# A change to a kernel

A Trainium2 kernel in raw Bass. Each change is traced through the code before it is run; then its result is given, and at the end why.

## The inputs

From the reference program:

~~~python
kernel_name = 'mk_conv_seq_d1_conv_nchw256_136b67'
_drawn_inputs = setup_inputs
def setup_inputs(seed: int = 0):
    np.random.seed(seed)
    _w = jnp.asarray
    def _rec_inputs():
        import jax
        import jax.numpy as jnp
        _gk = jax.random.key(seed)
        x = -0.0002928 + 1 * jax.random.normal(jax.random.fold_in(_gk, 1), (4, 256, 64, 64), jnp.float32)
        return x
    x = _rec_inputs()
    def _L0_conv_setup():
        import jax, jax.numpy as jnp
        import numpy as np
        B, C, H, W = (4, 256, 64, 64)
        CK = C // 8
        key = jax.random.key(seed)
        ks = jax.random.split(key, 9)
        s = 0.02
        return {'x': jax.random.normal(ks[0], (B, C, H, W), dtype=jnp.float32), 'Wq': jax.random.normal(ks[1], (CK, C), dtype=jnp.float32) * s, 'bq': jnp.zeros((CK,), dtype=jnp.float32), 'Wk': jax.random.normal(ks[2], (CK, C), dtype=jnp.float32) * s, 'bk': jnp.zeros((CK,), dtype=jnp.float32), 'Wv': jax.random.normal(ks[3], (C, C), dtype=jnp.float32) * s, 'bv': jnp.zeros((C,), dtype=jnp.float32), 'gamma': jnp.asarray(0.01, dtype=jnp.float32), 'Wf': jax.random.normal(ks[4], (C, 2 * C), dtype=jnp.float32) * s, 'bf': jnp.zeros((C,), dtype=jnp.float32)}
    _L0_conv_all = _L0_conv_setup()
    _L0_conv_in = {k: v for k, v in _L0_conv_all.items() if k in ('Wq', 'bq', 'Wk', 'bk', 'Wv', 'bv', 'gamma', 'Wf', 'bf', )}
    del _L0_conv_all
    return {
        "x": x,
        "L0_conv_Wq": _L0_conv_in["Wq"],
        "L0_conv_bq": _L0_conv_in["bq"],
        "L0_conv_Wk": _L0_conv_in["Wk"],
        "L0_conv_bk": _L0_conv_in["bk"],
        "L0_conv_Wv": _L0_conv_in["Wv"],
        "L0_conv_bv": _L0_conv_in["bv"],
        "L0_conv_gamma": _L0_conv_in["gamma"],
        "L0_conv_Wf": _L0_conv_in["Wf"],
        "L0_conv_bf": _L0_conv_in["bf"],
    }
def setup_inputs(seed=0):
    import zlib
    import numpy as np
    out = dict(_drawn_inputs(seed))
    spreads = {'L0_conv_bq': (0.0, 2.0),
     'L0_conv_bk': (0.0, 2.0),
     'L0_conv_bv': (0.0, 2.0),
     'L0_conv_bf': (0.0, 0.1)}
    factors = {'L0_conv_Wq': 25.934, 'L0_conv_Wk': 25.584, 'L0_conv_Wv': 25.517}
    for name, (base, spread) in spreads.items():
        noise = np.random.default_rng([zlib.crc32(name.encode()), seed]).standard_normal(out[name].shape)
        drawn = base * np.exp(spread * noise) if base else spread * noise
        out[name] = jnp.asarray(drawn.astype(out[name].dtype))
    for name, factor in factors.items():
        out[name] = (out[name] * factor).astype(out[name].dtype)
    return out
~~~

## The kernel

This version passes the check below. Parts that the changes do not touch are left out, as marked.

~~~python
import concourse.bass as bass
from concourse import mybir
from contextlib import ExitStack
F32 = mybir.dt.float32
F32R = mybir.dt.float32r
ALU = mybir.AluOpType
ACT = mybir.ActivationFunctionType
AX_X = mybir.AxisListType.X
P = 128
W = 512
def attention_conv(nc, x, wkqT, wv, wf1T, wf2T, vectors, out):
    IMAGES, C_IN, N = x.shape
    CK = wkqT.shape[1] // 2
    VECTORS = vectors.shape[1]
    KT = C_IN // P
    CHUNKS = N // W
    JT = N // P
    JC = W // P
    I = 256
    BLOCKS = N // I
    IT = I // P
    JQ = 4
    QUADS = JT // JQ
    STEPS = BLOCKS * QUADS
    SLOTS = 12
    AHEAD = 12
    HALVES = 2 * STEPS
    BANKS = 4
    CV = C_IN + 2
    LATE = CHUNKS - 2
    OUTS = 3
    R3 = 3 * CK
    SQ = 32
    GROUPS = P // SQ
    CT = C_IN // SQ
    LANDED = 16 * GROUPS
    SCALE = float(CK) ** -0.5
    assert C_IN == KT * P == 2 * P and R3 == 96 and CHUNKS == 8 and BLOCKS == 16 and QUADS == 8 and OUTS == 3
    BETWEEN = {2: 8, 3: 9, 4: 10, 5: 11}
    MADE = {q: k for k, q in enumerate((0, 1, 8, 2, 9, 3, 10, 4, 11, 5, 6, 7))}
    USES = [len(range(r, BLOCKS, OUTS)) for r in range(OUTS)]
    x_v = x.rearrange("b (k p) n -> b p k n", p=P)
    out_v = out.rearrange("b (c q) n -> b q c n", q=SQ)
    conv_d = nc.dram_tensor("conv_d", (IMAGES, C_IN, N), F32, kind="Internal").ap()
    conv_v = conv_d.rearrange("b (k p) n -> b p k n", p=P)
    conv_q = conv_d.rearrange("b (c q) n -> b q c n", q=SQ)
    with ExitStack() as ctx:
        def sb(name, shape, dt):
            return ctx.enter_context(nc.sbuf_tensor(name, shape, dt))
        def sem(name):
            return ctx.enter_context(nc.semaphore(name))
        keys = sb("keys", [R3, N], F32R)
        queries = sb("queries", [R3, N], F32R)
        val_hi = sb("val_hi", [P, JT, CV], F32R)
        val_lo = sb("val_lo", [P, JT, C_IN], F32R)
        raw = sb("raw", [P, SLOTS, JQ, I], F32)
        hi = sb("hi", [P, 2, JQ * I], F32R)
        lo = sb("lo", [P, 2, JQ * I], F32R)
        xf = sb("xf", [P, 2, KT, W], F32)
# ... lines 60 to 64 left out
        top_m = sb("top_m", [P, OUTS, I], F32)
# ... lines 66 to 79 left out
        kq_rest = sb("kq_rest", [P, W], F32)
        q_raw = sb("q_raw", [P, W], F32)
        bkkqq = sb("bkkqq", [P, 1], F32)
        vec = sb("vec", [P, VECTORS], F32)
        bias = sb("bias", [P, KT], F32)
        bv_c, bf_c, gam = vec[:, 0:KT], vec[:, KT:2 * KT], vec[:, 2 * KT:2 * KT + 1]
# ... lines 86 to 91 left out
        ps_s = ctx.enter_context(nc.psum_tensor("ps_s", [P, BANKS, 2, I], F32))
        ps_p = ctx.enter_context(nc.psum_tensor("ps_p", [P, 2, W], F32))
        ps_o = ctx.enter_context(nc.psum_tensor("ps_o", [P, 2, W], F32))
        wkq_loaded, wvf_loaded, wf2_loaded = sem("wkq_loaded"), sem("wvf_loaded"), sem("wf2_loaded")
        vec_loaded = sem("vec_loaded")
        wkq_hi_done, wf2_hi_done, wvf_hi_done = sem("wkq_hi_done"), sem("wf2_hi_done"), sem("wvf_hi_done")
        wkq_split, wf2_split, wvf_split = sem("wkq_split"), sem("wf2_split"), sem("wvf_split")
        wvf_ready, id_zeroed, id_made, ones_done = sem("wvf_ready"), sem("id_zeroed"), sem("id_made"), sem("ones_done")
        x_loaded = [sem(f"x_loaded{i}") for i in range(2)]
        x_hi_done, x_split = sem("x_hi_done"), sem("x_split")
        kq_ready, bkq_spread = sem("kq_ready"), sem("bkq_spread")
        k_rest_done, q_rest_done, k_copied, q_copied = sem("k_rest_done"), sem("q_rest_done"), sem("k_copied"), sem("q_copied")
        q_raw_done, q_rounded = sem("q_raw_done"), sem("q_rounded")
        kq_seen, wkq_zeroed = sem("kq_seen"), sem("wkq_zeroed")
        k_hi_done, q_hi_done, k_out, q_out = sem("k_hi_done"), sem("q_hi_done"), sem("k_out"), sem("q_out")
        conv_ready, conv_done = sem("conv_ready"), sem("conv_done")
# ... lines 108 to 113 left out
        m_done, sub0_half, sub0_done, hi0_half = sem("m_done"), sem("sub0_half"), sem("sub0_done"), sem("hi0_half")
        sub_done, hi_done, p_done, lo_done, pv_done = (
            sem("sub_done"), sem("hi_done"), sem("p_done"), sem("lo_done"), sem("pv_done"))
# ... lines 117 to 121 left out
        def span(c):
            return slice(c * W, (c + 1) * W)
        def snap(eng, value):
            return value if isinstance(value, int) else eng.snap(value)
        def store_piece(queue, b, n, i, g):
            at = n * I + i * P + g * SQ
            queue.dma_start(out_v[bass.ds(b, 1), :, :, at:at + SQ].rearrange("b q c n -> q (b c) n"),
                            result[g * SQ:(g + 1) * SQ, n % OUTS, :, i * SQ:(i + 1) * SQ]).then_inc(
                                stored[n % OUTS], 16)
        def images(eng, project, attend, finish_last):
            def project_image(b, first):
                for c in range(CHUNKS):
                    project(b, c, first)
            def attend_image(b, last_image):
                attend(b, 0, 0, last_image)
                with eng.Fori(0, 4) as t:
                    for k in range(1, 4):
                        attend(b, t * 3 + k, k % 3, last_image)
                for n in range(13, BLOCKS):
                    attend(b, n, n % 3, last_image)
# ... lines 142 to 149 left out
        def _(sp):
            def load_x(b, c):
                sp.dma_start(xf[:, c % 2], x_v[bass.ds(b, 1), :, :, span(c)].rearrange(
                    "b p k n -> p (b k) n")).then_inc(x_loaded[c % 2], 16)
            def store_conv(b, c):
                for ot in range(KT):
                    sp.wait_ge(conv_done, b * (2 * CHUNKS) + (2 * c + ot + 1))
                    sp.dma_start(conv_v[bass.ds(b, 1), :, ot, span(c)].rearrange("b p n -> p (b n)"),
                                 conv_st[:, ot]).then_inc(conv_stored[ot], 16)
            def load_conv(b, n):
                sp.wait_ge(stored[n % OUTS], b * (LANDED * IT * USES[n % OUTS]) + LANDED * IT * (n // OUTS + 1))
                for i in range(IT):
                    for g in range(GROUPS):
                        at = n * I + i * P + g * SQ
                        sp.dma_start(result[g * SQ:(g + 1) * SQ, n % OUTS, :, i * SQ:(i + 1) * SQ], conv_q[
                            bass.ds(b, 1), :, :, at:at + SQ].rearrange(
                            "b q c n -> q (b c) n")).then_inc(conv_loaded[n % OUTS], 16)
            def store(b, n):
                sp.wait_ge(finished, b * BLOCKS + (n + 1))
                for i in range(IT):
                    for g in range(GROUPS):
                        store_piece(sp, b, n, i, g)
            def store_last(b, n):
                for i in range(IT):
                    sp.wait_ge(half_finished, i + 1)
                    for g in range(GROUPS if i == 0 else GROUPS // 2):
                        store_piece(sp, b, n, i, g)
            def project_image(b, first):
                for c in range(CHUNKS):
                    if c + 2 < CHUNKS and (c > 0 or first):
                        sp.wait_ge(x_split, b * CHUNKS + (c + 1))
                        load_x(b, c + 2)
                    store_conv(b, c)
# ... lines 183 to 200 left out
                        load_conv(b, n + OUTS)
            for i in range(OUTS):
                sp.sem_inc(stored[i], LANDED * IT)
            load_x(0, 0)
            sp.dma_start(vec[:], vectors).then_inc(vec_loaded, 16)
            sp.dma_start(wf2_raw, wf2T.rearrange("(k p) n -> p k n", p=P)).then_inc(wf2_loaded, 16)
            sp.dma_start(wv_raw, wv.rearrange("(k p) n -> p k n", p=P)).then_inc(wvf_loaded, 16)
            sp.dma_start(wf1_raw, wf1T.rearrange("(k p) n -> p k n", p=P)).then_inc(wvf_loaded, 16)
            load_x(0, 1)
            project_image(0, True)
# ... lines 211 to 217 left out
        def _(pe):
# ... lines 219 to 230 left out
            def warm_up():
                pe.wait_ge(id_made, 1)
                for _ in range(12):
                    nc.tensor.matmul(ps_s[:, 0, 0, 0:P], ident[:], ident[:], start=True, stop=True)
            def product3(dst, a_hi, a_lo, b_hi, b_lo, halfway=None, hi_first=False):
                terms = [(a, b, k) for k in range(KT) for a, b in ((a_hi, b_hi), (a_hi, b_lo), (a_lo, b_hi))]
                if hi_first:
                    terms = ([(a, b_hi, k) for k in range(KT) for a in (a_hi, a_lo)]
                             + [(a_hi, b_lo, k) for k in range(KT)])
                for i, (a, b, k) in enumerate(terms):
                    if i == (KT * 2 if hi_first else len(terms) // 2) and halfway:
                        halfway()
                    last = nc.tensor.matmul(dst, a(k), b(k), start=(i == 0), stop=(i == len(terms) - 1))
                return last
            def x_hi(c):
                return hi[:, c % 2].rearrange("p (k n) -> p k n", k=KT)
            def x_lo(c):
                return lo[:, c % 2].rearrange("p (k n) -> p k n", k=KT)
            def scores(base, made, jq, n):
                for half in range(2):
                    h = 2 * made + half
                    if h >= BANKS:
                        pe.wait_ge(max_done, base + (h - BANKS + 1))
                    for jl in range(2):
                        j = jq * JQ + 2 * half + jl
                        last = nc.tensor.matmul(ps_s[:, h % BANKS, jl], keys[:, j * P:(j + 1) * P],
                                                queries[:, bass.ds(n * I, I)], start=True, stop=True)
                    last.then_inc(s_ready, 1)
            def project(b, c, first):
                C = snap(pe, b * CHUNKS + c)
                start = first and c == 0
                finishing = not first and c == 0
                last_chunk = c == CHUNKS - 1
                def project_kq(c, C):
                    pe.wait_ge(x_hi_done, C + 1)
                    for k in range(KT):
                        nc.tensor.matmul(ps_p[:, 0], wkq_both[:, k].rearrange("p u r c -> p (u r c)"), x_hi(c)[:, k, :],
                                         start=(k == 0), stop=False)
                    pe.wait_ge(x_split, C + 1)
                    for k in range(KT):
                        last = nc.tensor.matmul(ps_p[:, 0], wkq_high[:, k].rearrange("p u r c -> p (u r c)"),
                                                x_lo(c)[:, k, :], start=False, stop=(k == KT - 1))
                    last.then_inc(kq_ready, 1)
                def convolve(dst, ot, halfway=None):
                    product3(dst, lambda k: wf2_hi[:, k, ot * P:(ot + 1) * P],
                             lambda k: wf2_lo[:, k, ot * P:(ot + 1) * P],
                             lambda k: x_hi(c)[:, k, :], lambda k: x_lo(c)[:, k, :], halfway).then_inc(conv_ready, 1)
                def project_values(j):
                    if j % 2 == 0:
                        pe.wait_ge(v_free, C * 2 + (j // 2 + 1))
                    last = product3(ps_o[:, j // 2, (j % 2) * C_IN:(j % 2 + 1) * C_IN],
                                    lambda k: x_hi(c)[:, k, j * P:(j + 1) * P], lambda k: x_lo(c)[:, k, j * P:(j + 1) * P],
                                    lambda k: wvf_hi[:, k], lambda k: wvf_lo[:, k])
                    if j % 2:
                        last.then_inc(v_ready, 1)
                def early_scores(q):
                    scores(b * HALVES, MADE[q], q % QUADS, q // QUADS)
                if last_chunk:
                    pe.wait_ge(k_out, C + 1)
                    pe.wait_ge(k_copied, C + 1)
                    early_scores(c)
                    for j in range(JC):
                        project_values(j)
                    pe.wait_ge(q_raw_done, b * (CHUNKS - LATE) + (CHUNKS - LATE))
                    convolve(ps_p[:, 0], 0)
                    pe.wait_ge(conv_done, C * 2)
# ... lines 297 to 341 left out
            def attend(b, n, r, last_image):
                B = snap(pe, b * BLOCKS + n)
                Q = snap(pe, B * QUADS)
                H = snap(pe, Q * 2)
# ... lines 346 to 360 left out
                def values(t, i, v, p, width, opens, closes, tiles=range(JQ)):
                    for jl in tiles:
                        j = t * JQ + jl
                        last = nc.tensor.matmul(ps_o[:, i, 0:width], p[:, t % 2, jl * I + i * P:jl * I + (i + 1) * P],
                                                v[:, j, 0:width], start=opens and jl == 0, stop=closes and jl == JQ - 1,
                                                skip_group_check=True)
                    return last
                def lead(t, i):
                    if t == 0:
                        pe.wait_ge(o_scaled, B * IT + (i + 1 - IT))
                    values(t, i, val_hi, hi, CV, t == 0, False)
                    values(t, i, val_lo, hi, C_IN, False, False)
                def trail(t, i):
                    last = values(t, i, val_hi, lo, CV, False, t == QUADS - 1)
                    if i == IT - 1:
                        last.then_inc(pv_done, 1)
                    elif t == QUADS - 1:
                        last.then_inc(o_half_ready, 1)
                def lead_first():
                    pe.wait_ge(hi0_half, b + 1)
                    for two in (range(0, 2), range(2, JQ)):
                        if two[0]:
                            pe.wait_ge(hi_done, Q + 1)
                        for i in range(IT):
                            if two[0] == 0:
                                pe.wait_ge(v_free, b * (2 * CHUNKS) + (2 * CHUNKS + 1 + i))
                            values(0, i, val_hi, hi, CV, True, False, two)
                            values(0, i, val_lo, hi, C_IN, False, False, two)
                for t in range(QUADS):
                    if first and t == 2:
                        pe.wait_ge(q_out, b * CHUNKS + CHUNKS)
                        pe.wait_ge(q_copied, b * CHUNKS + CHUNKS)
                    if first and t == 0:
                        scores_ahead(t)
# ... lines 395 to 421 left out
        def _(act):
# ... lines 423 to 425 left out
            act.wait_ge(wkq_loaded, 16)
            nc.scalar.activation(wkq_high[:, :, :, 0], wkq_pair, ACT.Copy).then_inc(wkq_hi_done, 1)
            nc.scalar.activation(wkq_both[:, :, :, 0], wkq_pair, ACT.Copy).then_inc(wkq_hi_done, 1)
            def split_x(b, c):
                act.wait_ge(x_loaded[c % 2], b * (8 * CHUNKS) + 16 * (c // 2 + 1))
                nc.scalar.activation(hi[:, c % 2], xf[:, c % 2].rearrange("p k n -> p (k n)"),
                                     ACT.Copy).then_inc(x_hi_done, 1)
            def keep_scores(base, made, slot, folded=False):
                for half in range(2):
                    act.wait_ge(max_done if folded else s_ready, base + (2 * made + half + 1))
                    nc.scalar.activation(raw[:, slot, 2 * half:2 * half + 2], ps_s[:, (2 * made + half) % BANKS],
                                         ACT.Copy).then_inc(raw_done, 1)
            def project(b, c, first):
                C = snap(act, b * CHUNKS + c)
# ... lines 440 to 442 left out
                def kq_hi(c, C):
                    act.wait_ge(kq_ready, C + 1)
                    nc.scalar.activation(keys[0:CK, span(c)], ps_p[0:CK, 0], ACT.Identity,
                                         bias=bkkqq[0:CK]).then_inc(k_hi_done, 1)
                    if c < LATE:
                        nc.scalar.activation(queries[2 * CK:R3, span(c)], ps_p[2 * CK:R3, 0], ACT.Identity,
                                             bias=bkkqq[2 * CK:R3]).then_inc(q_hi_done, 1)
                    else:
                        act.wait_ge(q_out, C)
                        nc.scalar.activation(q_raw[2 * CK:P], ps_p[2 * CK:P, 0], ACT.Identity,
                                             bias=bkkqq[2 * CK:P]).then_inc(q_raw_done, 1)
                def conv_out(src, ot, C=C):
                    act.wait_ge(conv_ready, C * 2 + (ot + 1))
                    if not start:
                        act.wait_ge(conv_stored[ot], C * 16)
                    nc.scalar.activation(conv_st[:, ot], src, ACT.Identity, bias=bias[:, ot:ot + 1]).then_inc(conv_done, 1)
                def values_out(h):
                    act.wait_ge(v_ready, C * 2 + (h + 1))
                    nc.scalar.activation(val_hi[:, c * JC + 2 * h:c * JC + 2 * h + 2, 0:C_IN],
                                         ps_o[:, h].rearrange("p (j c) -> p j c", j=2), ACT.Copy).then_inc(v_hi_done, 1)
                def early_scores(q):
                    keep_scores(b * HALVES, MADE[q], q, last_chunk)
                if last_chunk:
# ... lines 466 to 472 left out
                    nc.scalar.activation(hi[:, 0, 0:2 * I], raw[:, 0, 0:2].rearrange("p j i -> p (j i)"), ACT.Exp,
                                         scale=SCALE).then_inc(hi0_half, 1)
                    act.wait_ge(sub0_done, b + 1)
                    nc.scalar.activation(hi[:, 0, 2 * I:4 * I], raw[:, 0, 2:4].rearrange("p j i -> p (j i)"), ACT.Exp,
                                         scale=SCALE).then_inc(hi_done, 1)
                    act.wait_ge(conv_done, C * 2 + 2)
                    exponential(b * STEPS, 0, 0)
                    return
                if start:
                    split_x(0, 0)
                    act.wait_ge(wf2_loaded, 16)
                    nc.scalar.activation(wf2_hi[:], wf2_raw, ACT.Copy).then_inc(wf2_hi_done, 1)
                    act.wait_ge(vec_loaded, 16)
                    act.wait_ge(bkq_spread, 1)
                kq_hi(c, C)
                if start:
                    act.wait_ge(wvf_ready, 1)
                    nc.scalar.activation(wvf_hi[:], ps_o[:, :, 0:C_IN], ACT.Copy, scale=gam).then_inc(wvf_hi_done, 1)
                    act.wait_ge(wvf_split, 1)
                if finishing:
                    act.wait_ge(pv_done, b * STEPS)
                elif not start:
# ... lines 495 to 501 left out
                if c == CHUNKS - 2:
                    kq_hi(c + 1, C + 1)
                    early_scores(c)
                else:
                    conv_out(ps_p[:, 1], 1)
                    early_scores(c)
            def exponential_hi(t, slot):
                nc.scalar.activation(hi[:, t % 2], raw[:, slot].rearrange("p j i -> p (j i)"), ACT.Exp,
                                     scale=SCALE).then_inc(hi_done, 1)
            def exponential(Q, t, slot):
                if not (isinstance(Q, int) and Q + t == 0):
                    act.wait_ge(lo_done, Q + t)
                nc.scalar.activation(ps_p[:].rearrange("p h n -> p (h n)"), raw[:, slot].rearrange("p j i -> p (j i)"),
                                     ACT.Exp, scale=SCALE).then_inc(p_done, 1)
            def attend(b, n, r, last_image):
                B = snap(act, b * BLOCKS + n)
                Q = snap(act, B * QUADS)
                H = snap(act, Q * 2)
# ... lines 520 to 534 left out
            def finish_last(b):
                act.wait_ge(half_finished, IT)
                for g in range(GROUPS // 2, GROUPS):
                    store_piece(act, b - 1, BLOCKS - 1, IT - 1, g)
            images(act, project, attend, finish_last)
        @block.vector
        def _(dve):
# ... lines 542 to 546 left out
            def spread_bkq():
                dve.wait_ge(vec_loaded, 16)
                nc.vector.memset(bkkqq[R3:P], 0.0)
                nc.vector.tensor_copy(bkkqq[0:CK], bkq[0:CK])
                last = nc.vector.tensor_copy(bkkqq[2 * CK:R3], bkq[CK:2 * CK])
                last.then_inc(bkq_spread, 1)
            def setup_wf2():
                dve.wait_ge(wf2_hi_done, 1)
                nc.vector.tensor_tensor(wf2_lo[:], wf2_raw, wf2_hi[:].bitcast(F32), ALU.subtract).then_inc(wf2_split, 1)
            def setup_values():
                dve.wait_ge(wvf_hi_done, 1)
                nc.vector.scalar_tensor_tensor(wvf_lo[:], ps_o[:, :, 0:C_IN], gam, wvf_hi[:].bitcast(F32),
                                               ALU.mult, ALU.subtract)
                nc.vector.scalar_tensor_tensor(bias[:], ps_s[:, 0, 0:KT, 0], gam, bf_c, ALU.mult, ALU.add).then_inc(wvf_split, 1)
            dve.sem_inc(v_free, 2)
            def split_x(C, c):
                dve.wait_ge(x_hi_done, C + 1)
                nc.vector.tensor_tensor(lo[:, c % 2], xf[:, c % 2].rearrange("p k n -> p (k n)"), hi[:, c % 2].bitcast(F32),
                                        ALU.subtract).then_inc(x_split, 1)
            def fold_scores(base, made, old, new, halves=(0, 1), at_once=False):
                for half in halves:
                    h = 2 * made + half
                    scores = ps_s[:, (2 * made + half) % BANKS]
                    dve.wait_ge(s_ready if at_once else raw_done, base + (h + 1))
                    if half == 0 and old is None:
                        nc.vector.tensor_copy(top[:, new], scores).then_inc(max_done, 1)
                    else:
                        dve.wait_ge(max_done, base + h)
                        nc.vector.tensor_tensor(top[:, new], scores, top[:, new if half else old],
                                                ALU.max).then_inc(max_done, 1)
            def reduce_top(folded):
                dve.wait_ge(max_done, folded)
                nc.vector.tensor_tensor(top_j[:], top[:, 0, 0], top[:, 0, 1], ALU.max).then_inc(top_j_done, 1)
            def turn_top(B):
                dve.wait_ge(top_j_done, B + 1)
                nc.vector.transpose(top_turned[:], top_j[:]).then_inc(top_t_done, 1)
            def reduce_turned(B):
                dve.wait_ge(top_t_done, B + 1)
                nc.vector.tensor_reduce(top_group[:].unsqueeze(2), top_turned[:].rearrange("p (u k) -> p u k", k=32), AX_X,
                                        ALU.max).then_inc(top_group_done, 1)
            def top_across(B):
                dve.wait_ge(top_group_done, B + 1)
                nc.vector.tensor_copy(top_over[:], top_group[P // 2:P]).then_inc(half_over, 1)
                dve.wait_ge(half_over, B + 1)
                nc.vector.tensor_tensor(top_half[:], top_group[0:P // 2], top_over[:], ALU.max).then_inc(half_done, 1)
                dve.wait_ge(half_done, B + 1)
                nc.vector.tensor_copy(top_over[0:32], top_half[32:64]).then_inc(quarter_over, 1)
                dve.wait_ge(quarter_over, B + 1)
                nc.vector.tensor_tensor(top_all[0:32], top_half[0:32], top_over[0:32], ALU.max).then_inc(quarter_done, 1)
                dve.wait_ge(quarter_done, B + 1)
                nc.vector.tensor_copy(top_all[32:64], top_all[0:32]).then_inc(half_filled, 1)
                dve.wait_ge(half_filled, B + 1)
                nc.vector.tensor_copy(top_all[64:P], top_all[0:64]).then_inc(top_all_done, 1)
            def spread_top(B, r):
                dve.wait_ge(top_all_done, B + 1)
                nc.vector.transpose(top_m[:, r], top_all[:].unsqueeze(2).broadcast_to((P, I // 32, 32))).then_inc(m_done, 1)
            def subtract_first(B):
                dve.wait_ge(m_done, B + 1)
                for half, done in enumerate((sub0_half, sub0_done)):
                    two = raw[:, 0, 2 * half:2 * half + 2]
                    nc.vector.tensor_tensor(two, two, top_m[:, 0].unsqueeze(1).broadcast_to((P, 2, I)),
                                            ALU.subtract).then_inc(done, 1)
            def split_p(Q, t):
                dve.wait_ge(p_done, Q + (t + 1))
                nc.vector.tensor_tensor(lo[:, t % 2], ps_p[:].rearrange("p h n -> p (h n)"), hi[:, t % 2].bitcast(F32),
                                        ALU.subtract).then_inc(lo_done, 1)
            def normalise(B, i, first=False):
                if i == 0:
                    dve.wait_ge(o_half_ready, B + 1)
                else:
                    dve.wait_ge(pv_done, B * QUADS + QUADS)
                nc.vector.reciprocal(inv[:, i:i + 1], ps_o[:, i, C_IN:C_IN + 1]).then_inc(inv_done, 1)
                dve.wait_ge(inv_done, B * IT + (i + 1))
                if i == 0 and not first:
                    dve.wait_ge(o_turned, B)
                nc.vector.tensor_scalar(o_norm[:, i], ps_o[:, i, 0:C_IN], inv[:, i:i + 1], None,
                                        ALU.mult).then_inc(o_scaled, 1)
            def turn_out(B):
                dve.wait_ge(o_scaled, (B + 1) * IT)
                nc.vector.transpose(o_turn[:], o_norm[:].rearrange("p i (c q) -> p c i q", q=SQ)).then_inc(o_turned, 1)
            def finish_image(b):
                normalise(b * BLOCKS - 1, 1)
                turn_out(b * BLOCKS - 1)
            def finish_tile(i):
                dve.wait_ge(o_scaled, IMAGES * BLOCKS * IT - IT + i + 1)
                nc.vector.transpose(o_turn[:, :, i], o_norm[:, i].rearrange("p (c q) -> p c q", q=SQ)).then_inc(half_turned, 1)
                dve.wait_ge(half_turned, i + 1)
                last = result[:, (BLOCKS - 1) % OUTS, :, i * SQ:(i + 1) * SQ]
                if i == 0:
                    dve.wait_ge(conv_loaded[0], IMAGES * (LANDED * IT * USES[0]))
                nc.vector.tensor_tensor(last, o_turn[:, :, i], last, ALU.add).then_inc(half_finished, 1)
            def finish_last(b):
                normalise(b * BLOCKS - 1, 1)
                finish_tile(1)
            def project(b, c, first):
                C = snap(dve, b * CHUNKS + c)
                start = first and c == 0
                finishing = not first and c == 0
                last_chunk = c == CHUNKS - 1
                def kq_lo(c, C):
                    dve.wait_ge(k_hi_done, C + 1)
                    nc.vector.scalar_tensor_tensor(kq_rest[CK:2 * CK], ps_p[0:CK, 0], bkkqq[0:CK],
                                                   keys[0:CK, span(c)].bitcast(F32), ALU.add,
                                                   ALU.subtract).then_inc(k_rest_done, 1)
                    dve.wait_ge(k_rest_done, C + 1)
                    nc.vector.tensor_tensor(keys[2 * CK:R3, span(c)], ps_p[CK:2 * CK, 0], kq_rest[CK:2 * CK],
                                            ALU.add).then_inc(k_out, 1)
                    if c >= LATE:
                        return
                    if c == 0 and not first:
                        dve.wait_ge(q_out, C)
                    dve.wait_ge(q_hi_done, b * LATE + (c + 1))
                    nc.vector.scalar_tensor_tensor(kq_rest[R3:P], ps_p[2 * CK:R3, 0], bkkqq[2 * CK:R3],
                                                   queries[2 * CK:R3, span(c)].bitcast(F32), ALU.add,
                                                   ALU.subtract).then_inc(q_rest_done, 1)
                    dve.wait_ge(q_rest_done, C + 1)
                    nc.vector.tensor_tensor(queries[CK:2 * CK, span(c)], ps_p[R3:P, 0], kq_rest[R3:P],
                                            ALU.add).then_inc(q_out, 1)
                def values_lo(h):
                    dve.wait_ge(v_hi_done, C * 2 + (h + 1))
                    j2 = slice(c * JC + 2 * h, c * JC + 2 * h + 2)
                    nc.vector.tensor_tensor(val_lo[:, j2, :], ps_o[:, h].rearrange("p (j c) -> p j c", j=2),
                                            val_hi[:, j2, 0:C_IN].bitcast(F32), ALU.subtract).then_inc(v_free, 1)
                def early_scores(q):
                    fold_scores(b * HALVES, MADE[q], None if q % QUADS == 0 else q // QUADS, q // QUADS,
                                at_once=last_chunk)
                if last_chunk:
# ... lines 674 to 676 left out
                    reduce_turned(b * BLOCKS)
                    top_across(b * BLOCKS)
                    spread_top(b * BLOCKS, 0)
                    subtract_first(b * BLOCKS)
                    values_lo(0)
                    values_lo(1)
                    split_p(b * STEPS, 0)
                    return
                if start:
                    spread_bkq()
                    split_x(0, 0)
                    setup_wf2()
                if finishing:
                    finish_image(b)
                kq_lo(c, C)
                if c == CHUNKS - 2:
                    split_x(C + 1, c + 1)
                if start:
                    setup_values()
                values_lo(0)
                values_lo(1)
                if c in BETWEEN:
# ... lines 699 to 702 left out
            def attend(b, n, r, last_image):
                B = snap(dve, b * BLOCKS + n)
                Q = snap(dve, B * QUADS)
                H = snap(dve, Q * 2)
# ... lines 707 to 739 left out
        def _(pool):
# ... lines 741 to 744 left out
            def subtract_top(r, slot):
                nc.gpsimd.tensor_tensor(raw[:, slot], raw[:, slot], top_m[:, r].unsqueeze(1).broadcast_to((P, JQ, I)),
                                        ALU.subtract).then_inc(sub_done, 1)
            def add_conv(B, r, loaded):
                pool.wait_ge(o_turned, B + 1)
                pool.wait_ge(conv_loaded[r], loaded)
                nc.gpsimd.tensor_tensor(result[:, r], o_turn[:].rearrange("p c i q -> p c (i q)"), result[:, r],
                                        ALU.add).then_inc(finished, 1)
            def finish_image(b):
                add_conv(b * BLOCKS - 1, 0, b * (LANDED * IT * USES[0]))
                pool.wait_ge(finished, b * BLOCKS)
            def project(b, c, first):
                if c == 0 and not first:
                    finish_image(b)
                C = snap(pool, b * CHUNKS + c)
                if c == CHUNKS - 1:
                    pool.wait_ge(q_out, C)
                elif c > 0:
                    pool.wait_ge(x_split, C + 1)
                pool.wait_ge(k_hi_done, C + 1)
                pool.sem_inc(kq_seen, 1)
                nc.gpsimd.tensor_copy(keys[CK:2 * CK, span(c)], keys[0:CK, span(c)]).then_inc(k_copied, 1)
                if c < LATE:
                    pool.wait_ge(q_hi_done, b * LATE + (c + 1))
                    pool.wait_ge(k_copied, C + 1)
                    pool.sem_inc(kq_seen, 1)
                    nc.gpsimd.tensor_copy(queries[0:CK, span(c)], queries[2 * CK:R3, span(c)]).then_inc(q_copied, 1)
                    pool.wait_ge(q_copied, C + 1)
                    pool.wait_ge(x_hi_done, C + 2)
                    nc.gpsimd.tensor_tensor(lo[:, (c + 1) % 2], xf[:, (c + 1) % 2].rearrange("p k n -> p (k n)"),
                                            hi[:, (c + 1) % 2].bitcast(F32), ALU.subtract).then_inc(x_split, 1)
                else:
                    L = snap(pool, b * (CHUNKS - LATE) + (c - LATE))
                    pool.wait_ge(k_copied, C + 1)
                    pool.wait_ge(q_raw_done, L + 1)
                    pool.sem_inc(kq_seen, 1)
                    nc.gpsimd.tensor_copy(queries[2 * CK:R3, span(c)], q_raw[2 * CK:R3]).then_inc(q_rounded, 1)
                    pool.wait_ge(q_rounded, L + 1)
                    pool.sem_inc(kq_seen, 1)
                    nc.gpsimd.tensor_copy(queries[0:CK, span(c)], queries[2 * CK:R3, span(c)]).then_inc(q_copied, 1)
                    pool.wait_ge(q_copied, C + 1)
                    pool.wait_ge(q_out, C)
                    nc.gpsimd.tensor_tensor(kq_rest[R3:P], q_raw[2 * CK:R3], queries[2 * CK:R3, span(c)].bitcast(F32),
                                            ALU.subtract).then_inc(q_rest_done, 1)
                    pool.wait_ge(q_rest_done, C + 1)
                    nc.gpsimd.tensor_tensor(queries[CK:2 * CK, span(c)], q_raw[R3:P], kq_rest[R3:P],
                                            ALU.add).then_inc(q_out, 1)
                if c == CHUNKS - 1:
                    pool.wait_ge(q_out, C + 1)
                    pool.wait_ge(sub0_done, b + 1)
                    pool.sem_inc(sub_done, 1)
                    subtract_top(0, 1)
            def attend(b, n, r, last_image):
                B = snap(pool, b * BLOCKS + n)
                last_block = isinstance(n, int) and n == BLOCKS - 1
                for t in range(QUADS):
# ... lines 801 to 804 left out
                        add_conv(B - 1, before, b * (LANDED * IT * USES[before]) + (use * (LANDED * IT) + LANDED * IT))
                    if t == QUADS - 3 and isinstance(n, int) and n == 0:
                        pool.wait_ge(raw_done, b * HALVES + 2 * AHEAD)
                    if t < QUADS - 2:
                        subtract_top(r, slot)
                    elif not last_block:
                        if t == QUADS - 2:
# ... lines 812 to 814 left out
def kernel(**inputs):
# ... lines 816 to 835 left out
    args = [nc.dram_tensor(name, a.shape, mybir.dt.from_np(a.dtype), kind="ExternalInput").ap()
            for name, a in arrays.items()]
    out = nc.dram_tensor("out", (images, c, h * w), F32, kind="ExternalOutput").ap()
# ... lines 839 to 842 left out
~~~

## The check

Each version is built for the chip and then run in the instruction-level simulator with its race detector on. The run must end, and the outputs must be finite and agree with the reference within bounds. A version can fail by a data race, a semaphore race, a deadlock, NaN or inf, wrong values, a read of memory that it has not written, or a refusal by the build. The simulator fills memory that was never written with NaN and refuses most reads of bytes that still belong to an earlier tile.

## Change 1, to the kernel above

~~~diff
--- before.py
+++ after.py
@@ -96,11 +96,15 @@
         vec_loaded = sem("vec_loaded")
         wkq_hi_done, wf2_hi_done, wvf_hi_done = sem("wkq_hi_done"), sem("wf2_hi_done"), sem("wvf_hi_done")
         wkq_split, wf2_split, wvf_split = sem("wkq_split"), sem("wf2_split"), sem("wvf_split")
+        bias_done = sem("bias_done")
         wvf_ready, id_zeroed, id_made, ones_done = sem("wvf_ready"), sem("id_zeroed"), sem("id_made"), sem("ones_done")
+        x0_loaded = [sem(f"x0_loaded{k}") for k in range(KT)]
+        x0_hi_half, x0_split = sem("x0_hi_half"), sem("x0_split")
         x_loaded = [sem(f"x_loaded{i}") for i in range(2)]
         x_hi_done, x_split = sem("x_hi_done"), sem("x_split")
         kq_ready, bkq_spread = sem("kq_ready"), sem("bkq_spread")
         k_rest_done, q_rest_done, k_copied, q_copied = sem("k_rest_done"), sem("q_rest_done"), sem("k_copied"), sem("q_copied")
+        k_doubled = sem("k_doubled")
         q_raw_done, q_rounded = sem("q_raw_done"), sem("q_rounded")
         kq_seen, wkq_zeroed = sem("kq_seen"), sem("wkq_zeroed")
         k_hi_done, q_hi_done, k_out, q_out = sem("k_hi_done"), sem("q_hi_done"), sem("k_out"), sem("q_out")
@@ -201,7 +205,9 @@
                         load_conv(b, n + OUTS)
             for i in range(OUTS):
                 sp.sem_inc(stored[i], LANDED * IT)
-            load_x(0, 0)
+            for k in range(KT):
+                sp.dma_start(xf[:, 0, k], x_v[0:1, :, k, 0:W].rearrange("b p n -> p (b n)")).then_inc(x0_loaded[k], 16)
+            sp.sem_inc(x_loaded[0], 16)
             sp.dma_start(vec[:], vectors).then_inc(vec_loaded, 16)
             sp.dma_start(wf2_raw, wf2T.rearrange("(k p) n -> p k n", p=P)).then_inc(wf2_loaded, 16)
             sp.dma_start(wv_raw, wv.rearrange("(k p) n -> p k n", p=P)).then_inc(wvf_loaded, 16)
@@ -262,12 +268,18 @@
                 finishing = not first and c == 0
                 last_chunk = c == CHUNKS - 1
                 def project_kq(c, C):
-                    pe.wait_ge(x_hi_done, C + 1)
                     for k in range(KT):
+                        if first and c == 0 and k == 0:
+                            pe.wait_ge(x0_hi_half, 1)
+                        else:
+                            pe.wait_ge(x_hi_done, C + 1)
                         nc.tensor.matmul(ps_p[:, 0], wkq_both[:, k].rearrange("p u r c -> p (u r c)"), x_hi(c)[:, k, :],
                                          start=(k == 0), stop=False)
-                    pe.wait_ge(x_split, C + 1)
                     for k in range(KT):
+                        if first and c == 0 and k == 0:
+                            pe.wait_ge(x0_split, 1)
+                        else:
+                            pe.wait_ge(x_split, C + 1)
                         last = nc.tensor.matmul(ps_p[:, 0], wkq_high[:, k].rearrange("p u r c -> p (u r c)"),
                                                 x_lo(c)[:, k, :], start=False, stop=(k == KT - 1))
                     last.then_inc(kq_ready, 1)
@@ -287,7 +299,7 @@
                     scores(b * HALVES, MADE[q], q % QUADS, q // QUADS)
                 if last_chunk:
                     pe.wait_ge(k_out, C + 1)
-                    pe.wait_ge(k_copied, C + 1)
+                    pe.wait_ge(k_doubled, b + 1)
                     early_scores(c)
                     for j in range(JC):
                         project_values(j)
@@ -387,7 +399,7 @@
                             values(0, i, val_hi, hi, CV, True, False, two)
                             values(0, i, val_lo, hi, C_IN, False, False, two)
                 for t in range(QUADS):
-                    if first and t == 2:
+                    if first and t == QUADS - 1:
                         pe.wait_ge(q_out, b * CHUNKS + CHUNKS)
                         pe.wait_ge(q_copied, b * CHUNKS + CHUNKS)
                     if first and t == 0:
@@ -426,6 +438,11 @@
             act.wait_ge(wkq_loaded, 16)
             nc.scalar.activation(wkq_high[:, :, :, 0], wkq_pair, ACT.Copy).then_inc(wkq_hi_done, 1)
             nc.scalar.activation(wkq_both[:, :, :, 0], wkq_pair, ACT.Copy).then_inc(wkq_hi_done, 1)
+            def split_first():
+                for k in range(KT):
+                    act.wait_ge(x0_loaded[k], 16)
+                    nc.scalar.activation(hi[:, 0, k * W:(k + 1) * W], xf[:, 0, k], ACT.Copy).then_inc(
+                        x0_hi_half if k == 0 else x_hi_done, 1)
             def split_x(b, c):
                 act.wait_ge(x_loaded[c % 2], b * (8 * CHUNKS) + 16 * (c // 2 + 1))
                 nc.scalar.activation(hi[:, c % 2], xf[:, c % 2].rearrange("p k n -> p (k n)"),
@@ -444,13 +461,19 @@
                     act.wait_ge(kq_ready, C + 1)
                     nc.scalar.activation(keys[0:CK, span(c)], ps_p[0:CK, 0], ACT.Identity,
                                          bias=bkkqq[0:CK]).then_inc(k_hi_done, 1)
+                    if c == CHUNKS - 1:
+                        nc.scalar.activation(keys[CK:2 * CK, span(c)], ps_p[0:CK, 0], ACT.Identity,
+                                             bias=bkkqq[0:CK]).then_inc(k_doubled, 1)
+                        return
                     if c < LATE:
                         nc.scalar.activation(queries[2 * CK:R3, span(c)], ps_p[2 * CK:R3, 0], ACT.Identity,
                                              bias=bkkqq[2 * CK:R3]).then_inc(q_hi_done, 1)
                     else:
-                        act.wait_ge(q_out, C)
-                        nc.scalar.activation(q_raw[2 * CK:P], ps_p[2 * CK:P, 0], ACT.Identity,
-                                             bias=bkkqq[2 * CK:P]).then_inc(q_raw_done, 1)
+                        q_keep(c, C)
+                def q_keep(c, C):
+                    act.wait_ge(q_out, C)
+                    nc.scalar.activation(q_raw[2 * CK:P], ps_p[2 * CK:P, 0], ACT.Identity,
+                                         bias=bkkqq[2 * CK:P]).then_inc(q_raw_done, 1)
                 def conv_out(src, ot, C=C):
                     act.wait_ge(conv_ready, C * 2 + (ot + 1))
                     if not start:
@@ -479,7 +502,7 @@
                     exponential(b * STEPS, 0, 0)
                     return
                 if start:
-                    split_x(0, 0)
+                    split_first()
                     act.wait_ge(wf2_loaded, 16)
                     nc.scalar.activation(wf2_hi[:], wf2_raw, ACT.Copy).then_inc(wf2_hi_done, 1)
                     act.wait_ge(vec_loaded, 16)
@@ -488,7 +511,7 @@
                 if start:
                     act.wait_ge(wvf_ready, 1)
                     nc.scalar.activation(wvf_hi[:], ps_o[:, :, 0:C_IN], ACT.Copy, scale=gam).then_inc(wvf_hi_done, 1)
-                    act.wait_ge(wvf_split, 1)
+                    act.wait_ge(bias_done, 1)
                 if finishing:
                     act.wait_ge(pv_done, b * STEPS)
                 elif not start:
@@ -502,6 +525,7 @@
                 if c == CHUNKS - 2:
                     kq_hi(c + 1, C + 1)
                     early_scores(c)
+                    q_keep(c + 1, C + 1)
                 else:
                     conv_out(ps_p[:, 1], 1)
                     early_scores(c)
@@ -556,13 +580,19 @@
             def setup_values():
                 dve.wait_ge(wvf_hi_done, 1)
                 nc.vector.scalar_tensor_tensor(wvf_lo[:], ps_o[:, :, 0:C_IN], gam, wvf_hi[:].bitcast(F32),
-                                               ALU.mult, ALU.subtract)
-                nc.vector.scalar_tensor_tensor(bias[:], ps_s[:, 0, 0:KT, 0], gam, bf_c, ALU.mult, ALU.add).then_inc(wvf_split, 1)
+                                               ALU.mult, ALU.subtract).then_inc(wvf_split, 1)
+                nc.vector.scalar_tensor_tensor(bias[:], ps_s[:, 0, 0:KT, 0], gam, bf_c, ALU.mult,
+                                               ALU.add).then_inc(bias_done, 1)
             dve.sem_inc(v_free, 2)
             def split_x(C, c):
                 dve.wait_ge(x_hi_done, C + 1)
                 nc.vector.tensor_tensor(lo[:, c % 2], xf[:, c % 2].rearrange("p k n -> p (k n)"), hi[:, c % 2].bitcast(F32),
                                         ALU.subtract).then_inc(x_split, 1)
+            def split_first():
+                for k in range(KT):
+                    dve.wait_ge(x0_hi_half if k == 0 else x_hi_done, 1)
+                    nc.vector.tensor_tensor(lo[:, 0, k * W:(k + 1) * W], xf[:, 0, k], hi[:, 0, k * W:(k + 1) * W].bitcast(F32),
+                                            ALU.subtract).then_inc(x0_split if k == 0 else x_split, 1)
             def fold_scores(base, made, old, new, halves=(0, 1), at_once=False):
                 for half in halves:
                     h = 2 * made + half
@@ -600,12 +630,11 @@
             def spread_top(B, r):
                 dve.wait_ge(top_all_done, B + 1)
                 nc.vector.transpose(top_m[:, r], top_all[:].unsqueeze(2).broadcast_to((P, I // 32, 32))).then_inc(m_done, 1)
-            def subtract_first(B):
+            def subtract_first(B, half):
                 dve.wait_ge(m_done, B + 1)
-                for half, done in enumerate((sub0_half, sub0_done)):
-                    two = raw[:, 0, 2 * half:2 * half + 2]
-                    nc.vector.tensor_tensor(two, two, top_m[:, 0].unsqueeze(1).broadcast_to((P, 2, I)),
-                                            ALU.subtract).then_inc(done, 1)
+                two = raw[:, 0, 2 * half:2 * half + 2]
+                nc.vector.tensor_tensor(two, two, top_m[:, 0].unsqueeze(1).broadcast_to((P, 2, I)),
+                                        ALU.subtract).then_inc(sub0_done if half else sub0_half, 1)
             def split_p(Q, t):
                 dve.wait_ge(p_done, Q + (t + 1))
                 nc.vector.tensor_tensor(lo[:, t % 2], ps_p[:].rearrange("p h n -> p (h n)"), hi[:, t % 2].bitcast(F32),
@@ -644,6 +673,9 @@
                 finishing = not first and c == 0
                 last_chunk = c == CHUNKS - 1
                 def kq_lo(c, C):
+                    k_lo(c, C)
+                    q_lo(c, C)
+                def k_lo(c, C):
                     dve.wait_ge(k_hi_done, C + 1)
                     nc.vector.scalar_tensor_tensor(kq_rest[CK:2 * CK], ps_p[0:CK, 0], bkkqq[0:CK],
                                                    keys[0:CK, span(c)].bitcast(F32), ALU.add,
@@ -651,6 +683,7 @@
                     dve.wait_ge(k_rest_done, C + 1)
                     nc.vector.tensor_tensor(keys[2 * CK:R3, span(c)], ps_p[CK:2 * CK, 0], kq_rest[CK:2 * CK],
                                             ALU.add).then_inc(k_out, 1)
+                def q_lo(c, C):
                     if c >= LATE:
                         return
                     if c == 0 and not first:
@@ -677,22 +710,24 @@
                     reduce_turned(b * BLOCKS)
                     top_across(b * BLOCKS)
                     spread_top(b * BLOCKS, 0)
-                    subtract_first(b * BLOCKS)
+                    subtract_first(b * BLOCKS, 0)
                     values_lo(0)
                     values_lo(1)
+                    subtract_first(b * BLOCKS, 1)
                     split_p(b * STEPS, 0)
                     return
                 if start:
                     spread_bkq()
-                    split_x(0, 0)
+                    split_first()
                     setup_wf2()
                 if finishing:
                     finish_image(b)
-                kq_lo(c, C)
+                k_lo(c, C)
+                if start:
+                    setup_values()
+                q_lo(c, C)
                 if c == CHUNKS - 2:
                     split_x(C + 1, c + 1)
-                if start:
-                    setup_values()
                 values_lo(0)
                 values_lo(1)
                 if c in BETWEEN:
@@ -753,6 +788,22 @@
             def finish_image(b):
                 add_conv(b * BLOCKS - 1, 0, b * (LANDED * IT * USES[0]))
                 pool.wait_ge(finished, b * BLOCKS)
+            def late_queries(b, c):
+                C = snap(pool, b * CHUNKS + c)
+                L = snap(pool, b * (CHUNKS - LATE) + (c - LATE))
+                pool.wait_ge(q_raw_done, L + 1)
+                pool.sem_inc(kq_seen, 1)
+                nc.gpsimd.tensor_copy(queries[2 * CK:R3, span(c)], q_raw[2 * CK:R3]).then_inc(q_rounded, 1)
+                pool.wait_ge(q_rounded, L + 1)
+                pool.sem_inc(kq_seen, 1)
+                nc.gpsimd.tensor_copy(queries[0:CK, span(c)], queries[2 * CK:R3, span(c)]).then_inc(q_copied, 1)
+                pool.wait_ge(q_copied, C + 1)
+                pool.wait_ge(q_out, C)
+                nc.gpsimd.tensor_tensor(kq_rest[R3:P], q_raw[2 * CK:R3], queries[2 * CK:R3, span(c)].bitcast(F32),
+                                        ALU.subtract).then_inc(q_rest_done, 1)
+                pool.wait_ge(q_rest_done, C + 1)
+                nc.gpsimd.tensor_tensor(queries[CK:2 * CK, span(c)], q_raw[R3:P], kq_rest[R3:P],
+                                        ALU.add).then_inc(q_out, 1)
             def project(b, c, first):
                 if c == 0 and not first:
                     finish_image(b)
@@ -761,9 +812,12 @@
                     pool.wait_ge(q_out, C)
                 elif c > 0:
                     pool.wait_ge(x_split, C + 1)
-                pool.wait_ge(k_hi_done, C + 1)
-                pool.sem_inc(kq_seen, 1)
-                nc.gpsimd.tensor_copy(keys[CK:2 * CK, span(c)], keys[0:CK, span(c)]).then_inc(k_copied, 1)
+                if c < CHUNKS - 1:
+                    pool.wait_ge(k_hi_done, C + 1)
+                    pool.sem_inc(kq_seen, 1)
+                    nc.gpsimd.tensor_copy(keys[CK:2 * CK, span(c)], keys[0:CK, span(c)]).then_inc(k_copied, 1)
+                else:
+                    pool.sem_inc(k_copied, 1)
                 if c < LATE:
                     pool.wait_ge(q_hi_done, b * LATE + (c + 1))
                     pool.wait_ge(k_copied, C + 1)
@@ -773,24 +827,10 @@
                     pool.wait_ge(x_hi_done, C + 2)
                     nc.gpsimd.tensor_tensor(lo[:, (c + 1) % 2], xf[:, (c + 1) % 2].rearrange("p k n -> p (k n)"),
                                             hi[:, (c + 1) % 2].bitcast(F32), ALU.subtract).then_inc(x_split, 1)
-                else:
-                    L = snap(pool, b * (CHUNKS - LATE) + (c - LATE))
+                elif c < CHUNKS - 1:
                     pool.wait_ge(k_copied, C + 1)
-                    pool.wait_ge(q_raw_done, L + 1)
-                    pool.sem_inc(kq_seen, 1)
-                    nc.gpsimd.tensor_copy(queries[2 * CK:R3, span(c)], q_raw[2 * CK:R3]).then_inc(q_rounded, 1)
-                    pool.wait_ge(q_rounded, L + 1)
-                    pool.sem_inc(kq_seen, 1)
-                    nc.gpsimd.tensor_copy(queries[0:CK, span(c)], queries[2 * CK:R3, span(c)]).then_inc(q_copied, 1)
-                    pool.wait_ge(q_copied, C + 1)
-                    pool.wait_ge(q_out, C)
-                    nc.gpsimd.tensor_tensor(kq_rest[R3:P], q_raw[2 * CK:R3], queries[2 * CK:R3, span(c)].bitcast(F32),
-                                            ALU.subtract).then_inc(q_rest_done, 1)
-                    pool.wait_ge(q_rest_done, C + 1)
-                    nc.gpsimd.tensor_tensor(queries[CK:2 * CK, span(c)], q_raw[R3:P], kq_rest[R3:P],
-                                            ALU.add).then_inc(q_out, 1)
+                    late_queries(b, c)
                 if c == CHUNKS - 1:
-                    pool.wait_ge(q_out, C + 1)
                     pool.wait_ge(sub0_done, b + 1)
                     pool.sem_inc(sub_done, 1)
                     subtract_top(0, 1)
@@ -805,6 +845,10 @@
                         add_conv(B - 1, before, b * (LANDED * IT * USES[before]) + (use * (LANDED * IT) + LANDED * IT))
                     if t == QUADS - 3 and isinstance(n, int) and n == 0:
                         pool.wait_ge(raw_done, b * HALVES + 2 * AHEAD)
+                    if t == 3 and isinstance(n, int) and n == 0:
+                        pool.wait_ge(sub_done, B * QUADS + (t + 2))
+                        late_queries(b, CHUNKS - 1)
+                        pool.wait_ge(q_out, b * CHUNKS + CHUNKS)
                     if t < QUADS - 2:
                         subtract_top(r, slot)
                     elif not last_block:
~~~

### Trace

1. The diff in order:
- Semaphores: `bias_done`, `x0_loaded[2]`, `x0_hi_half`, `x0_split`, `k_doubled`, six in all.
- SP: the first x load becomes two DMAs into `xf[:, 0, k]`, plus `sem_inc(x_loaded[0], 16)`.
- PE: `project_kq` waits per half at first; chunk 7 waits `k_doubled`; the `q_out`/`q_copied` wait moves from t=2 to t=7.
- ACT: `split_first`; `kq_hi(7)` writes `keys[CK:2*CK]`; `q_keep(7)` follows `early_scores(6)`; `bias_done` replaces `wvf_split`.
- DVE: `setup_values` increments twice; `split_first`; `subtract_first` is cut by half; `k_lo` and `q_lo` have `setup_values` between them.
- Pool: `late_queries`; chunk 7's key copy becomes `sem_inc(k_copied, 1)`; chunk 7's queries move to attend n=0, t=3.

2. First load. Can a reader of `xf[:, 0]` start early, given that `x_loaded[0]` reaches 16 without data? The first printed reader of chunk 0 is ACT `split_first`, which waits `x0_loaded[k] >= 16` for each k. Each semaphore has one DMA, so 16 means landed. `split_x(0, 2)` waits `x_loaded[0] >= 32`, which is 16 from `sem_inc` and 16 from the chunk 2 load. That load is issued after `x_split >= 1`. Shapes: `xf[:, 0, k]` is [128, 512] and the source is [128, 512].

3. Half semaphores. ACT writes `hi[:, 0, 0:512]` with `x0_hi_half`, then `hi[:, 0, 512:1024]` with `x_hi_done` = 1. DVE mirrors this with `x0_split`, then `x_split` = 1. The Trainium skill's TensorE page gives ACT and DVE strict FIFO queues, so the second increment covers the first half. PE k=0 reads only `x_hi(0)[:, 0]`, columns 0:512, and k=1 waits for `x_hi_done >= 1`. The low half is the same. For b=1, `first` is false and the wait is `C + 1` = 9. SP's reload of `xf[:, 0]` after `x_split >= 1` follows both DVE reads and, through `x_hi_done`, both ACT reads.

4. `wvf_split` now fires before `bias`. Could PE overwrite `ps_s` bank 0 while DVE still reads `ps_s[:, 0, 0:KT, 0]`? `scores` with made=0 writes h=0, bank 0, with no `max_done` wait. It reads queries chunk 0, whose middle rows DVE writes in `q_lo`, and `q_lo` now comes after `setup_values`. A PE wait on `q_out >= 1` therefore implies that the bias read is over. PE's wait for chunk 0 is in left-out lines, but those reads need one. `ps_o` is read by `wvf_lo` before `wvf_split`, and by ACT before `wvf_hi_done`. ACT uses `bias` in `conv_out` after `bias_done`.

5. Does moving `q_lo` behind `setup_values` close a cycle? DVE waits `wvf_hi_done`; ACT reaches it after `kq_hi(0)` and `wvf_ready`. PE's fold is left out; nothing printed makes it need queries. ACT's `bias_done` wait follows its own `wvf_hi_done` increment. No cycle is visible.

6. New ACT instruction: `keys[CK:2*CK, span(7)]` from `ps_p[0:CK, 0]`, 32 partitions starting at 32 from partitions starting at 0. ACT may read PSUM and write SBUF; the bias `bkkqq[0:CK]` has the input's partitions. Value: the same Identity with the same rounding to F32R as `keys[0:CK]`, so it equals the old copy. PE chunk 7 waits `k_doubled >= b + 1`, one increment per image, since `kq_hi(7)` is called once.

7. PSUM collision. `k_hi_done` fires before the doubled read, and DVE `k_lo(7)` reads `ps_p[0:CK, 0]`, the same bank and quadrant 0, after `k_hi_done >= C + 1`. The PSUM page counts a read against a read as a collision. Can these overlap? DVE reaches chunk 7 after its chunk 6 body. There `fold_scores` for q=6 uses `at_once=False`, so it waits `raw_done`. MADE[6]=10, so the waits are base+21 and base+22. ACT makes those in `early_scores(6)`, issued after `kq_hi(7)` and hence after the doubled read. FIFO completion orders doubled read, `raw_done`, fold, then `k_lo(7)`. The DVE call of `early_scores(6)` is in the left-out lines 699-702, yet `max_done` must be counted for half 22 before chunk 7 proceeds. The order holds.

8. `q_keep(7)` reads `ps_p[64:128, 0]`, quadrants 2 and 3, possibly beside `k_lo(7)` on quadrants 0 and 1. Different quadrants do not collide. PE overwrites bank 0 in `convolve(ps_p[:, 0], 0)` after `k_out`, `k_doubled` and `q_raw_done >= 2b + 2`, so every reader is done. `q_raw` itself: `q_keep(7)` waits `q_out >= 8b + 7`, which Pool's last read for chunk 6 increments. Next image's chunk 6 write waits `q_out >= 8b + 14`, after the late reads.

9. Cycle check there: ACT `q_keep(7)` needs Pool `late_queries(b, 6)`, which needs `q_raw_done` 2b+1 and `q_out` 8b+6 from DVE chunk 5. Neither depends on `q_keep(7)`.

10. Pool chunk 7: after `q_out >= 8b + 7`, `sem_inc(k_copied)` takes it from 8b+7 to 8b+8; earlier increments were waited for. Next image chunk 0 waits 8b+9, which only its own copy makes. In image 0, `sub_done` reads 1 by `sem_inc`, 2 after `subtract_top(0, 1)`, and 5 after t=0,1,2. The t=3 wait is `B*8 + 5`, met exactly. Then `late_queries(b, 7)`: L+1 = 2b+2, `q_copied` 8b+8, `q_out` from 7 to 8. t=3,4,5 bring `sub_done` to 8. The removed wait on `q_out` 8 reappears after the late call.

11. Readers of queries columns 3584:4096 are blocks 14 and 15. PE scores at n=0 run 12 steps ahead: t=6 gives step 18, block 2. The t=7 wait on `q_out` and `q_copied` 8b+8 precedes all later blocks. `scores_ahead` is left out, but AHEAD bounds it. Pool needs nothing from PE t=7 to finish t=3, so the wait cannot lock. Pool's `kq_rest[96:128]` is next written by DVE after `q_out >= 8(b+1)`.

12. DVE last chunk: `values_lo(0)` and `values_lo(1)` now precede `sub0_done`. A lock would need ACT's `values_out` behind its `sub0_done` wait. After that wait the printed ACT lines are one Exp, the `conv_done` wait, `exponential` and `return`, so `values_out` lies earlier, in 466-472. If it sat behind `sub0_half`, that increment is still issued first. `raw[:, 0, 2:4]` is read by ACT only after `sub0_done`, and Pool also waits for it.

13. Weighing: no printed line yields a fault. The riskiest new access is the doubled ACT read of bank 0, quadrant 0, against DVE `k_lo(7)`; `dve.wait_ge(s_ready if at_once else raw_done, base + (h + 1))` for q=6 orders it. Residual doubt lies in the left-out PE waits for chunk 0. The forecast is a pass.

Verdict before the run: it passes the check (chance of passing: 83 in 100).

### Result

The version failed with a data race.

~~~text
PsumBankConflict: PSUM bank conflict (core 0): DVE READ(ps_p) and the earlier Activation READ(ps_p) both use PSUM bank 4, partitions 0-31, and nothing orders them: the earlier instruction is Activation instruction #78 and engine DVE is only synchronized with Activation instructions through #77.
Prior Instruction I-6819 : ACT Activation out=[dt.float32r@keys_set+134656:[[4096, 32], [1, 512]]] in=[dt.float32@ps_p_set:[[1024, 32], [1, 512]], dt.float32@bkkqq_set:[[1, 32], [1, 1]], 1, 0] func=ActivationFunctionType.Identity  update:S[k_doubled]++1
Current Instruction I-8790 : DVE TensorScalarPtr wait:S[k_hi_done]>=8 out=[dt.float32@kq_rest_set+16384:[[512, 32], [1, 512]]] in=[dt.float32@ps_p_set:[[1024, 32], [1, 512]], dt.float32@bkkqq_set:[[1, 32], [1, 1]], dt.float32@keys_set+3584:[[4096, 32], [1, 512]]] op0=AluOpType.add reverse0=False op1=AluOpType.subtract reverse1=False apply_transpose=False is_tensor_scalar_addr=False is_scalar_tensor_tensor=True is_tensor_tensor_scan=False negate_second_output=False  update:S[k_rest_done]++1
~~~

## Trying a fix

The message names two reads of `ps_p` bank 4, partitions 0-31. The earlier, I-6819, is the activation that adds 1 to `k_doubled`, ACT #78; the later, I-8790, is the first instruction of DVE `k_lo(7)`, with `k_hi_done` >= 8. That count is reached by the activation before it, #77, so nothing covers #78. Change 1 set this off by adding the `k_doubled` activation behind the `k_hi_done` increment. Step 7 puts `k_lo(7)` after the fold of q=6; the missing order shows that this fold does not precede it, so the call is likely in left-out lines ahead of the fold. The repair can order DVE's read after #78. A `k_doubled` wait in `k_lo` does so wherever the call stands. `q_keep(7)` reads only partitions 64-127, so it needs nothing.

~~~diff
--- before.py
+++ after.py
@@ -678,4 +678,6 @@
                 def k_lo(c, C):
                     dve.wait_ge(k_hi_done, C + 1)
+                    if c == CHUNKS - 1:
+                        dve.wait_ge(k_doubled, b + 1)
                     nc.vector.scalar_tensor_tensor(kq_rest[CK:2 * CK], ps_p[0:CK, 0], bkkqq[0:CK],
                                                    keys[0:CK, span(c)].bitcast(F32), ALU.add,
~~~

`k_doubled` gains one increment per image, so `b + 1` in `k_lo(7)` is reached exactly when the doubled read of image b has ended. ACT issues that read directly after the `k_hi_done` one, with no wait between, so no cycle arises. Later increments follow the counted one on the same engine. The remaining risk is a second fault hidden by this one, in the moved `late_queries`, `q_keep` or PE's wait at `QUADS - 1`; a pass is more likely. Chance of passing: 82 in 100.

The patched version passed the check.

The run confirms that DVE's wait on `k_doubled` closes the reported conflict, and it shows no second fault; the patched version was not run on a chip. The patch cures the fault and keeps all of change 1. It gives up only the start of `k_lo(7)` beside ACT's doubled read, an overlap that is not allowed. That the call stands ahead of the fold remains a guess at left-out lines.

## Why change 1 failed

The deciding rule is in the Trainium skill's PSUM page: two engines on one bank and quadrant collide, reads against reads included, and colliding reads mostly return wrong data. Before the change, ACT's next read of `ps_p` after the chunk 7 `k_hi_done` was `ps_p[2 * CK:P, 0]`, in other quadrants, and Pool doubled the keys from SBUF. A chip would be harmed when the two reads overlap, which is likely; that was not run.

The trace in hindsight. Step 7 found the exact pair and then closed it wrongly: "FIFO completion orders doubled read, `raw_done`, fold, then `k_lo(7)`." It assumed that `k_lo(7)` is called in the chunk 7 body. No printed line puts it there.

The printed code pointed the other way. `kq_lo(c, C)` takes its own arguments, as ACT's `kq_hi(c + 1, C + 1)` does in chunk 6, and DVE also runs `split_x(C + 1, c + 1)` in chunk 6. The three left-out lines before `reduce_turned` likely hold `early_scores`, `reduce_top` and `turn_top`, which leaves no room for the call. So `k_lo(7)` very likely belongs to chunk 6, ahead of the fold.

Step 13 repeated the false closure. Step 4 also rests on a PE wait on `q_out` that is not printed, as it says itself. The patched version differs from the failing one only in DVE's wait on `k_doubled`, and it passed, so no fault showed there. The counts in step 7 (base+21, base+22) and step 10 are right.

To carry over. When an engine gets a further PSUM access, read or write, after the one that carries the semaphore, check every other engine released by that semaphore for the same bank and quadrant, reads included. Close the pair only with a wait whose place before the reader is shown, allowing for helpers called one chunk ahead.
